# First layer norm's normalisation moved from the vector engine to the scalar engine, with a per-row shift column and two new semaphores

A Trainium2 kernel in raw Bass, reviewed for correctness before it was run.

## The reference

~~~python
import numpy as np
import jax
import jax.numpy as jnp
def _softmax(x, axis=-1):
    return jax.nn.softmax(x, axis=axis)
def _gelu(x):
    return jax.nn.gelu(x, approximate=True)
def _silu(x):
    return jax.nn.silu(x)
def _sigmoid(x):
    return jax.nn.sigmoid(x)
def _layernorm(x, axis=-1, eps=1e-05):
    m = jnp.mean(x, axis=axis, keepdims=True)
    v = jnp.var(x, axis=axis, keepdims=True)
    return (x - m) / jnp.sqrt(v + eps)
def _scatter_add(tgt, idx, src, axis=0):
    return tgt.at[idx].add(src)
def _segment_sum(src, seg, n):
    return jax.ops.segment_sum(src, seg, n)
kernel_name = 'mk_xattn_ffn_d1_seqx_r8_cc98d9'
def setup_inputs(seed: int=0):
    np.random.seed(seed)
    _w = jnp.asarray
    def _rec_inputs():
        import jax
        import jax.numpy as jnp
        _rk = jax.random.key(seed)
        x = 7.22e-05 + 1 * jax.random.normal(jax.random.fold_in(_rk, 1), (64, 64, 256), jnp.float32)
        _lenS = 64 - jax.random.randint(jax.random.fold_in(_rk, 7), (64,), 0, max(1, 64 // 4) + 1, jnp.int32)
        _lenS2 = 64 - jax.random.randint(jax.random.fold_in(_rk, 8), (64,), 0, max(1, 64 // 4) + 1, jnp.int32)
        _ctx_512P = jax.random.normal(jax.random.fold_in(_rk, 11), (64, 16, 64), jnp.float32)
        _ctx_512c = jax.random.dirichlet(jax.random.fold_in(_rk, 511), 0.3 * jnp.ones((16,), jnp.float32), (64, 64))
        _ctx_512t = jnp.einsum('bsk,bkd->bsd', _ctx_512c, _ctx_512P)
        _ctx_512t = _ctx_512t * jax.lax.rsqrt(jnp.mean(jnp.square(_ctx_512t)) + 1e-12) * 0.953939
        ctx_512 = -0.000514642 + 1.00011 * (_ctx_512t + 0.3 * jax.random.normal(jax.random.fold_in(_rk, 611), (64, 64, 64), jnp.float32))
        return (x, ctx_512)
    x, ctx_512 = _rec_inputs()
    def _L0_xattn_setup():
        import jax, jax.numpy as jnp
        import numpy as np
        B, S, H, NH, L = (2, 256, 256, 16, 64)
        HD = H // NH
        key = jax.random.key(seed)
        k1, k2, k3, k4, k5 = jax.random.split(key, 5)
        scale = 0.02
        return {'q': jax.random.normal(k1, (B, S, H), dtype=jnp.float32), 'latent_kv': jax.random.normal(k2, (B, S, L), dtype=jnp.float32), 'Wq': jax.random.normal(k3, (H, H), dtype=jnp.float32) * scale, 'Wkv_expand': jax.random.normal(k4, (2 * H, L), dtype=jnp.float32) * scale, 'Wout': jax.random.normal(k5, (H, H), dtype=jnp.float32) * scale}
    _L0_xattn_all = _L0_xattn_setup()
    _L0_xattn_in = {k: v for k, v in _L0_xattn_all.items() if k in ('Wq', 'Wkv_expand', 'Wout')}
    del _L0_xattn_all
    def _L0_ffn_setup():
        import jax, jax.numpy as jnp
        import numpy as np
        from jax import lax
        B, S, H = (1, 256, 256)
        E, I, TOP_K = (64, 64, 8)
        SHARED_I = 64
        key = jax.random.key(seed)
        ks = jax.random.split(key, 8)
        sc = 0.02
        return {'hidden_states': jax.random.normal(ks[0], (B, S, H), jnp.float32), 'router_w': jax.random.normal(ks[1], (E, H), jnp.float32) * sc, 'gate_up_proj': jax.random.normal(ks[2], (E, 2 * I, H), jnp.float32) * sc, 'down_proj': jax.random.normal(ks[3], (E, H, I), jnp.float32) * sc, 'shared_gate_w': jax.random.normal(ks[4], (SHARED_I, H), jnp.float32) * sc, 'shared_up_w': jax.random.normal(ks[5], (SHARED_I, H), jnp.float32) * sc, 'shared_down_w': jax.random.normal(ks[6], (H, SHARED_I), jnp.float32) * sc, 'shared_expert_gate_w': jax.random.normal(ks[7], (1, H), jnp.float32) * sc}
    _L0_ffn_all = _L0_ffn_setup()
    _L0_ffn_in = {k: v for k, v in _L0_ffn_all.items() if k in ('router_w', 'gate_up_proj', 'down_proj', 'shared_gate_w', 'shared_up_w', 'shared_down_w', 'shared_expert_gate_w')}
    del _L0_ffn_all
    return {'x': x, 'ctx_512': ctx_512, 'L0_xattn_Wq': _L0_xattn_in['Wq'], 'L0_xattn_Wkv_expand': _L0_xattn_in['Wkv_expand'], 'L0_xattn_Wout': _L0_xattn_in['Wout'], 'L0_ffn_router_w': _L0_ffn_in['router_w'], 'L0_ffn_gate_up_proj': _L0_ffn_in['gate_up_proj'], 'L0_ffn_down_proj': _L0_ffn_in['down_proj'], 'L0_ffn_shared_gate_w': _L0_ffn_in['shared_gate_w'], 'L0_ffn_shared_up_w': _L0_ffn_in['shared_up_w'], 'L0_ffn_shared_down_w': _L0_ffn_in['shared_down_w'], 'L0_ffn_shared_expert_gate_w': _L0_ffn_in['shared_expert_gate_w']}
def reference(x, ctx_512, L0_xattn_Wq, L0_xattn_Wkv_expand, L0_xattn_Wout, L0_ffn_router_w, L0_ffn_gate_up_proj, L0_ffn_down_proj, L0_ffn_shared_gate_w, L0_ffn_shared_up_w, L0_ffn_shared_down_w, L0_ffn_shared_expert_gate_w):
    import jax
    import jax.numpy as jnp
    def _L0_xattn_ref(q, latent_kv, Wq, Wkv_expand, Wout):
        import jax, jax.numpy as jnp
        import numpy as np
        B, S, H, NH, L = (2, 256, 256, 16, 64)
        HD = H // NH
        b, sq, _ = q.shape
        sk = latent_kv.shape[1]
        qp = q @ Wq.T
        kv = latent_kv @ Wkv_expand.T
        k, v = jnp.split(kv, 2, axis=-1)
        qh = qp.reshape(b, sq, NH, HD).transpose(0, 2, 1, 3)
        kh = k.reshape(b, sk, NH, HD).transpose(0, 2, 1, 3)
        vh = v.reshape(b, sk, NH, HD).transpose(0, 2, 1, 3)
        inv_sqrt_d = 1.0 / jnp.sqrt(jnp.float32(HD))
        scores = jnp.einsum('bhqd,bhkd->bhqk', qh, kh) * inv_sqrt_d
        causal = jnp.tril(jnp.ones((sq, sk), dtype=bool))
        scores = jnp.where(causal, scores, jnp.finfo(scores.dtype).min)
        attn = jax.nn.softmax(scores, axis=-1)
        out = jnp.einsum('bhqk,bhkd->bhqd', attn, vh)
        out = out.transpose(0, 2, 1, 3).reshape(b, sq, H)
        return out @ Wout.T
    def _L0_ffn_ref(hidden_states, router_w, gate_up_proj, down_proj, shared_gate_w, shared_up_w, shared_down_w, shared_expert_gate_w):
        import jax, jax.numpy as jnp
        import numpy as np
        from jax import lax
        B, S, H = (1, 256, 256)
        E, I, TOP_K = (64, 64, 8)
        SHARED_I = 64
        b, s, h_dim = hidden_states.shape
        h = hidden_states.reshape(-1, h_dim)
        T = h.shape[0]
        shared = jnp.dot(jax.nn.silu(jnp.dot(h, shared_gate_w.T)) * jnp.dot(h, shared_up_w.T), shared_down_w.T)
        shared = jax.nn.sigmoid(jnp.dot(h, shared_expert_gate_w.T)) * shared
        logits = jnp.dot(h, router_w.T)
        probs = jax.nn.softmax(logits.astype(jnp.float32), axis=-1)
        top_vals, top_idx = lax.top_k(probs, TOP_K)
        top_vals = top_vals / jnp.sum(top_vals, axis=-1, keepdims=True)
        top_vals = top_vals.astype(h.dtype)
        comb = jnp.zeros((T, E), h.dtype).at[jnp.arange(T)[:, None], top_idx].add(top_vals)
        def body(acc, xs):
            wgu, wd, w_e = xs
            g, u = jnp.split(jnp.dot(h, wgu.T), 2, axis=-1)
            eo = jnp.dot(jax.nn.silu(g) * u, wd.T)
            return (acc + eo * w_e[:, None], None)
        expert_out, _ = lax.scan(body, jnp.zeros_like(h), (gate_up_proj, down_proj, comb.T))
        return (expert_out + shared).reshape(b, s, h_dim)
    x = x + _L0_xattn_ref(_layernorm(x, axis=-1), ctx_512, L0_xattn_Wq, L0_xattn_Wkv_expand, L0_xattn_Wout)
    x = x + _L0_ffn_ref(_layernorm(x, axis=-1), L0_ffn_router_w, L0_ffn_gate_up_proj, L0_ffn_down_proj, L0_ffn_shared_gate_w, L0_ffn_shared_up_w, L0_ffn_shared_down_w, L0_ffn_shared_expert_gate_w)
    return x
_drawn_inputs = setup_inputs
def setup_inputs(seed=0):
    import zlib
    import numpy as np
    out = dict(_drawn_inputs(seed))
    spreads = {}
    factors = {'L0_xattn_Wq': 33.541,
     'L0_ffn_router_w': 8.0,
     'L0_ffn_gate_up_proj': 8.0,
     'L0_ffn_down_proj': 8.0,
     'L0_ffn_shared_gate_w': 8.0,
     'L0_ffn_shared_up_w': 8.0,
     'L0_ffn_shared_down_w': 8.0,
     'L0_ffn_shared_expert_gate_w': 8.0}
    for name, (base, spread) in spreads.items():
        noise = np.random.default_rng([zlib.crc32(name.encode()), seed]).standard_normal(out[name].shape)
        drawn = base * np.exp(spread * noise) if base else spread * noise
        out[name] = jnp.asarray(drawn.astype(out[name].dtype))
    for name, factor in factors.items():
        out[name] = (out[name] * factor).astype(out[name].dtype)
    return out
~~~

## The kernel before

This version passed the check below.

Parts that the change does not touch are left out, as marked.

~~~python
from contextlib import ExitStack
import concourse.bass as bass
from concourse import mybir
F32 = mybir.dt.float32
BF16 = mybir.dt.bfloat16
I32 = mybir.dt.int32
U32 = mybir.dt.uint32
ALU = mybir.AluOpType
ACT = mybir.ActivationFunctionType
AX = mybir.AxisListType
P = 128
SEQ = 64
D = 256
KC = D // P
L = 64
NH, HD = 16, 16
HP = NH // 2
TOKENS = 64 * SEQ
NB = TOKENS // P
E, I, TOPK = 64, 64, 8
LN_EPS = 1e-5
SCORE_SCALE = HD ** -0.5
PVW = 2 * HD + 2
W8 = I + 1 + I + E
ROW = D + 2
HB = NB // 2
REGION = HB + 1
SPARE = E * REGION
TH = -(-(HB * TOPK + E - 1) // 8) * 8
TILES = 2 * TH
PAIRS = TILES // 2
NP = 4
SUM_FROM = PAIRS // 2 + 8
SUM_TO = SUM_FROM + 4 * HB
NS = 8
PAD_FROM = HB + 6
NOWHERE = 1 << 20
LN_EXP_SET = 6
MASKED = -1e30
REMOVED = -3e38
C_IDENT, C_UPPER, C_CAUSAL, C_EXPERT, C_REGION = 0, P, 2 * P, 2 * P + 4 * SEQ, 2 * P + 4 * SEQ + E
C_WIDTH = C_REGION + E
def build(nc, x, ctxT, wq, wk, wv, wo, w8, sd, wgu, wd, consts, out):
    xf = x.rearrange("b s d -> (b s) d")
    of = out.rearrange("b s d -> (b s) d")
    dispatch = [nc.dram_tensor(f"dispatch{h}", [(SPARE + 1) * P, ROW], F32, kind="Internal").ap() for h in range(2)]
    results = nc.dram_tensor("results", [TOKENS * TOPK, D], F32, kind="Internal").ap()
    with ExitStack() as es:
        def sb(name, shape, dt=F32):
            return es.enter_context(nc.sbuf_tensor(name, shape, dt))
        def sem(name):
            return es.enter_context(nc.semaphore(name))
        ps = es.enter_context(nc.psum_tensor("ps", [P, 8, 512], F32))
        X = sb("X", [P, NB, D])
        WGU = sb("WGU", [P, E, KC, 2 * I])
        WD = sb("WD", [P, E, D])
        H2 = sb("H2", [P, 2 * TOPK * ROW])
        WQ = sb("WQ", [P, KC, D])
        WO = sb("WO", [P, KC, D])
        WE = sb("WE", [P, KC, W8])
        wide = sb("wide", [P, 4 * D + 2 * KC * P + 2 * HP * PVW])
        SM = sb("SM", [P, 4, 4, SEQ])
        PT = sb("PT", [P, HP, P])
# ... lines 64 to 70 left out
        expertno = sb("expertno", [P, E])
        regionrow = sb("regionrow", [P, E])
        places = sb("places", [P, TOPK], I32)
        junk = sb("junk", [P, TOPK, E], BF16)
        maskb = sb("maskb", [P, E], BF16)
        msum = sb("msum", [P, E], BF16)
        msum0 = sb("msum0", [P, E], BF16)
        small = sb("small", [P, 408])
        used = [0]
        def operand(n):
            used[0] += n
            return wide[:, used[0] - n:used[0]]
        xh = operand(D)
        xhT = operand(D).rearrange("p (c t) -> p c t", c=KC)
        qT = operand(D).rearrange("p (c t) -> p c t", c=KC)
        attn = operand(D).rearrange("p (h a d) -> p h a d", h=HP, a=2)
        kM = operand(2 * KC * P).rearrange("p (a t) -> p a t", a=2 * KC)
        VBD = operand(2 * HP * PVW).rearrange("p (b h c) -> p b h c", b=2, h=HP)
        up = WD[L:P].rearrange("p e d -> p (e d)")
        WK = up[:, 0:512].rearrange("p (a m) -> p a m", a=2 * KC)
        WV = up[:, 512:768].rearrange("p (a m) -> p a m", a=2)
        CTX = up[:, 768:1024].rearrange("p (s t) -> p s t", s=2)
        SD = up[:, 1024:1280]
        hsT = up[:, 1280:1408]
        at = [0]
        def cut(n):
            at[0] += n
            return small[:, at[0] - n:at[0]]
        st1, st2 = cut(6), cut(6)
        mv1 = cut(4).rearrange("p (s c) -> p s c", s=2)
        mv2 = cut(2)
        ln1, ln2, rstd1, rstd2, eps, one = cut(1), cut(1), cut(2), cut(1), cut(1), cut(1)
        mx, rden = cut(NH), cut(NH)
        top, dtop, ew, idxf, posf = cut(8), cut(8), cut(8), cut(8), cut(8)
        wsum, rsum = cut(1), cut(1)
        idx = cut(8).bitcast(U32)
        posi_ = cut(2 * TOPK).bitcast(I32)
        posi = posi_.rearrange("p (s k) -> p s k", s=2)
        result_at = posi_.rearrange("p (s t) -> p s t", t=2)
        row_weight = cut(2 * TOPK).rearrange("p (s t) -> p s t", t=2)
        eg, hs = cut(I + 1), cut(I)
        pose, rep = cut(E), cut(E)
        h2x = H2[:, :].rearrange("p (s k c) -> p s k c", s=2, k=TOPK)
        stage = SM[:, :, :, :].rearrange("p a b c -> p (a b c)")
        xt = wide[:, 0:NP * 2 * ROW].rearrange("p (s t c) -> p s t c", s=NP, t=2)
        eo = H2[:, NP * 2 * ROW:NP * 2 * (ROW + D)].rearrange("p (s t c) -> p s t c", s=NP, t=2)
        xTs = PT[:, :, :].rearrange("p (s t k) r -> p s t k r", s=2, t=2)
        smf = SM[:, :, :, :].rearrange("p a b c -> p (a b c)")
        gate = smf[:, 0:4 * I].rearrange("p (s t c) -> p s t c", s=2, t=2)
        hid = smf[:, 4 * I:8 * I].rearrange("p (s t c) -> p s t c", s=2, t=2)
        hTs = smf[0:I, 8 * I:8 * I + 4 * P].rearrange("p (s t r) -> p s t r", s=2, t=2)
        padrow = sb("padrow", [1, 2, E], I32)
        padding = sb("padding", [P, ROW])
        cin = kM[0:E, 0, 0:8]
        cii = kM[0:E, 1, 0:8].bitcast(I32)
        colb = sb("colb", [E, 4], BF16)
        tilei = WQ[0:E, :, :].rearrange("p a b -> p (a b)")[:, 0:TH].bitcast(I32)
        tilef = WQ[0:E, :, :].rearrange("p a b -> p (a b)")[:, TH:2 * TH]
        rowf = [xh[0:1, 0:TH], xhT[0:1, :, :].rearrange("p a b -> p (a b)")[:, 0:TH]]
        geb = attn[0:E, :, :, :].rearrange("p a b c -> p (a b c)")[:, 0:TH].bitcast(BF16).rearrange(
            "p (h t) -> p h t", h=2)
        etab = WE[0:1, :, :].rearrange("p a b -> p (a b)")[:, 0:TILES].bitcast(I32)
        rtab = WO[0:1, :, :].rearrange("p a b -> p (a b)")[:, 0:TILES].bitcast(I32)
        res0 = H2[:, 0:TOPK * D].rearrange("p (h k d) -> p h k d", h=2, k=TOPK)
        totals = [attnT[:, :, :].rearrange("p a b -> p (a b)"), h2T[:, :, :].rearrange("p a b -> p (a b)")]
        res = WGU[:, :, :, :].rearrange("p e k m -> p (e k m)").rearrange("p (s k d) -> p s k d", s=NS, k=TOPK)
        S_ps = ps[:, 0:4, 0:256].rearrange("p r (a t) -> p r a t", a=4)
        k_ps = ps[:, 0, :].rearrange("p (a t) -> p a t", a=2 * KC)
        wo_ps = ps[:, 1, 0:D]
        q_ps = ps[:, 2, 0:D].rearrange("p (c t) -> p c t", c=KC)
        xT_ps = ps[:, 3, 0:D].rearrange("p (c t) -> p c t", c=KC)
        hsT_ps = ps[0:I, 3, 0:P]
        v_ps = ps[:, 4, 0:D].rearrange("p (b m) -> p b m", b=2)
        aT_ps = ps[:, 5, 0:D].rearrange("p (c t) -> p c t", c=KC)
        pv_ps = ps[:, 5, 0:HP * PVW].rearrange("p (h c) -> p h c", h=HP)
        PT_ps = [ps[:, b, :].rearrange("p (j t) -> p j t", j=4) for b in (5, 7)]
        pre_ps = ps[:, 6, 0:E]
        cnt_ps = ps[0:1, 6, E:2 * E]
        sd_ps = ps[:, 6, 0:D]
        h2T_ps = ps[:, 7, 0:D].rearrange("p (c t) -> p c t", c=KC)
        g8_ps = ps[:, 7, 0:W8]
        g_ps, sg_ps, u_ps, lg_ps = (g8_ps[:, 0:I], g8_ps[:, I:I + 1], g8_ps[:, I + 1:2 * I + 1], g8_ps[:, 2 * I + 1:W8])
        consts_in = sem("consts_in")
        weights_in = sem("weights_in")
        experts_in = sem("experts_in")
        x_in = [sem("x_in0"), sem("x_in1")]
        ctx_in = [sem("ctx_in0"), sem("ctx_in1")]
        zeroed = sem("zeroed")
        SETUP = 12
        setup = sem("setup")
        places_made = sem("places_made")
        (stats1_done, var1_ready, ln1_done, rstd1_ready, xh_ready, xhT_made, xhT_ready, k_made, k_ready, v_made,
         v_ready, q_made, q_ready, s_made, mx_ready, sm_ready, p_ready, pt_made, pt_ready, pv_made, rden_ready,
         an_ready, attnT_made, attnT_ready, wo_made, x1_ready, stats2_done, var2_ready, ln2_done, rstd2_ready,
         h2_ready, h2c_ready, h2T_made, h2T_ready, g8_made, top_ready, rep_ready, dtop_ready, mask_ready, idx_ready,
         idxf_ready, ew_ready, rsum_ready, w_ready, eg_ready, egl_ready, egs_ready, hsg_ready, hs_ready, pre_made,
         hsT_made, hsT_ready, sd_made, resid_ready, pose_ready, posf_ready, pos_ready, msum_ready, place_ready) = (
            sem(n) for n in (
                "stats1_done var1_ready ln1_done rstd1_ready xh_ready xhT_made xhT_ready k_made k_ready v_made "
                "v_ready q_made q_ready s_made mx_ready sm_ready p_ready pt_made pt_ready pv_made rden_ready "
                "an_ready attnT_made attnT_ready wo_made x1_ready stats2_done var2_ready ln2_done rstd2_ready "
                "h2_ready h2c_ready h2T_made h2T_ready g8_made top_ready rep_ready dtop_ready mask_ready idx_ready "
                "idxf_ready ew_ready rsum_ready w_ready eg_ready egl_ready egs_ready hsg_ready hs_ready pre_made "
                "hsT_made hsT_ready sd_made resid_ready pose_ready posf_ready pos_ready msum_ready place_ready").split())
        dispatched = [sem("dispatched0"), sem("dispatched1")]
        counts_made, tab_step, tab_ready, ends_made, rows_made, tileno_ready = (
            sem(n) for n in "counts_made tab_step tab_ready ends_made rows_made tileno_ready".split())
        spare_in, pads_in = sem("spare_in"), [sem("pads_in0"), sem("pads_in1")]
        halved, half_counts, padrow_ready, padding_ready = (
            sem(n) for n in "halved half_counts padrow_ready padding_ready".split())
        xt_in = [sem(f"xt_in{s}") for s in range(NP)]
        scattered = [sem(f"scattered{s}") for s in range(NP)]
        xT_made, xT_ready, tags_ready, gu_made, gate_ready, hid_ready, hT_made, hT_ready, eo_made, eo_ready = (
            sem(n) for n in
            "xT_made xT_ready tags_ready gu_made gate_ready hid_ready hT_made hT_ready eo_made eo_ready".split())
        res_in = [sem(f"res_in{s}") for s in range(NS)]
        res0_in = [sem("res0_in0"), sem("res0_in1")]
        quarter_done, quarter_added = sem("quarter_done"), sem("quarter_added")
        red_done, out_ready = sem("red_done"), sem("out_ready")
        out_in = [sem("out_in0"), sem("out_in1")]
        block = es.enter_context(nc.Block())
        def steps(eng, step, second=None):
            for i in range(5):
                step(i, i % 2)
            with eng.Fori(5, HB + 1 - (2 - 1), 2) as i:
                step(i, 1)
                step(i + 1, 0)
            for i in range(HB + 1, HB + 5):
                if i == HB + 3 and second:
                    step = second
# ... lines 201 to 206 left out
        passed = {}
        def apart(eng):
            if eng not in passed:
                passed[eng] = sem(f"passed{len(passed)}")
# ... lines 211 to 241 left out
        def _(sp):
# ... lines 243 to 248 left out
            def load_context(i, s):
                if there(i):
                    if not early(i, 2):
                        sp.wait_ge(v_made, i - 1)
                    sp.dma_start(CTX[:, s, :], ctxT[i]).then_inc(ctx_in[s], 16)
            def load(i, s):
# ... lines 255 to 268 left out
            EPB = E // 8
# ... lines 270 to 354 left out
        def _(pe):
            pe.wait_ge(setup, SETUP)
            pe.wait_ge(weights_in, 16 * 6)
            def transpose_xh(i):
                if there(i):
                    pe.wait_ge(xh_ready, i + 1)
                    pe.wait_ge(sm_ready, i)
                    for c in range(KC):
                        t = pe.transpose(xT_ps[:, c, :], xh[:, c * P:(c + 1) * P], ident[:, :])
                    t.then_inc(xhT_made, 1)
            def project_k(i, s):
                if there(i):
                    pe.wait_ge(ctx_in[s], block_count(i, s))
                    for a in range(2 * KC):
                        t = pe.matmul(k_ps[:, a, :], WK[:, a, :], CTX[:, s, :], start=True, stop=True)
                    t.then_inc(k_made, 1)
            def project_v(i, s):
                if there(i):
                    pe.wait_ge(v_ready, i)
                    apart(pe)
                    for b in range(2):
                        for a in range(2):
                            t = pe.matmul(v_ps[a * SEQ:(a + 1) * SEQ, b, :], CTX[:, s, b * SEQ:(b + 1) * SEQ],
                                          WV[:, a, :], start=True, stop=True)
                    t.then_inc(v_made, 1)
            def project_q(i):
                if there(i):
                    pe.wait_ge(xhT_ready, i + 1)
                    for c in range(KC):
                        for kc in range(KC):
# ... lines 385 to 387 left out
            def scores(i):
                if there(i):
                    pe.wait_ge(q_ready, i + 1)
                    pe.wait_ge(k_ready, i + 1)
                    if not (isinstance(i, int) and i < 2):
                        pe.wait_ge(x1_ready, i - 1)
# ... lines 394 to 467 left out
            def transpose_hs(i):
                if there(i):
                    pe.wait_ge(hs_ready, i + 1)
                    pe.wait_ge(xhT_ready, min(i + 4, NB) if isinstance(i, int) else i + 4)
                    apart(pe)
                    pe.transpose(hsT_ps, hs, ident[:, :]).then_inc(hsT_made, 1)
            def shared_down(i):
# ... lines 475 to 536 left out
            def transpose_hidden(m, u):
                if pair_there(m):
                    pe.wait_ge(hid_ready, m + 1)
                    if not early(m, 2):
                        pe.wait_ge(hT_ready, m - 1)
                    apart(pe)
                    for t in range(2):
                        n = pe.transpose(ps[0:I, 4 + u % 2, t * P:(t + 1) * P], hid[:, u % 2, t, :], ident[:, :])
# ... lines 545 to 562 left out
        def _(act):
# ... lines 564 to 566 left out
            def gates(i):
                if there(i):
                    act.wait_ge(g8_made, i + 1)
                    act.wait_ge(hs_ready, i)
                    act.activation(eg, g8_ps[:, 0:I + 1], ACT.Exp, scale=-1.0).then_inc(eg_ready, 1)
                    act.wait_ge(eg_ready, i + 1)
                    act.activation(eg, eg, ACT.Ln, bias=one).then_inc(egl_ready, 1)
                    act.wait_ge(egl_ready, i + 1)
                    act.activation(eg, eg, ACT.Exp, scale=-1.0).then_inc(egs_ready, 1)
            def copy_xhT(i):
                if there(i):
                    act.wait_ge(xhT_made, i + 1)
                    act.wait_ge(q_made, i)
                    act.copy(xhT[:, :, :], xT_ps).then_inc(xhT_ready, 1)
            def copy_k(i):
                if there(i):
                    act.wait_ge(k_made, i + 1)
                    act.wait_ge(s_made, i)
                    act.copy(kM[:, :, :], k_ps).then_inc(k_ready, 1)
            def copy_v(i):
                if there(i):
                    act.wait_ge(v_made, i + 1)
                    act.wait_ge(pv_made, i)
                    for a in range(2):
# ... lines 591 to 602 left out
                    act.wait_ge(q_made, i + 1)
                    act.copy(qT[:, :, :], q_ps).then_inc(q_ready, 1)
            def choice_weights(i):
                if there(i):
                    act.wait_ge(dtop_ready, i + 1)
                    act.wait_ge(w_ready, i)
                    act.activation(ew, dtop, ACT.Exp, accum_out=wsum).then_inc(ew_ready, 1)
            def copy_hsT(i):
                if there(i):
                    act.wait_ge(hsT_made, i + 1)
                    act.wait_ge(sd_made, i)
                    act.copy(hsT, hsT_ps).then_inc(hsT_ready, 1)
            def copy_p(i):
                if there(i):
                    for h in range(2):
                        act.wait_ge(pt_made, i * 2 + 1 + h)
                        if h == 0:
                            act.wait_ge(pv_made, i)
                        act.copy(PT[:, 4 * h:4 * h + 4, :], PT_ps[h]).then_inc(pt_ready, 1)
            def copy_h2T(i):
                if there(i):
                    act.wait_ge(h2T_made, i + 1)
                    act.wait_ge(g8_made, i)
                    act.copy(h2T[:, :, :], h2T_ps).then_inc(h2T_ready, 1)
            def rstd_1(i, s):
                if there(i):
                    act.wait_ge(var1_ready, i + 1)
                    act.wait_ge(rstd1_ready, i)
                    act.activation(ln1, mv1[:, s, 1:2], ACT.Ln, bias=eps).then_inc(ln1_done, 1)
                    act.wait_ge(ln1_done, i + 1)
                    act.activation(rstd1[:, s:s + 1], ln1, ACT.Exp, scale=-0.5).then_inc(rstd1_ready, 1)
            def rstd_2(i):
                if there(i):
                    act.wait_ge(var2_ready, i + 1)
                    act.wait_ge(rstd2_ready, i)
                    act.activation(ln2, mv2[:, 1:2], ACT.Ln, bias=eps).then_inc(ln2_done, 1)
                    act.wait_ge(ln2_done, i + 1)
                    act.activation(rstd2, ln2, ACT.Exp, scale=-0.5).then_inc(rstd2_ready, 1)
            def repeat_h2(i, s):
                if there(i):
                    act.wait_ge(h2_ready, i + 1)
                    act.copy(h2x[:, s, 1:TOPK, 0:D],
                             h2x[:, s, 0:1, 0:D].broadcast_to([P, TOPK - 1, D])).then_inc(h2c_ready, 1)
            def exponentials(i):
                if there(i):
                    act.wait_ge(sm_ready, i + 1)
                    act.activation(SM[:, :, :, :], SM[:, :, :, :], ACT.Exp, scale=SCORE_SCALE).then_inc(p_ready, 1)
            def step(i, s):
                gates(i - 3)
                copy_xhT(i)
                copy_v(i - 1)
                copy_k(i)
                choice_weights(i - 3)
                copy_attnT(i - 2)
                copy_hsT(i - 3)
                copy_q(i)
                copy_p(i - 1)
                rstd_2(i - 2)
                rstd_1(i + 2, s)
                copy_h2T(i - 2)
                repeat_h2(i - 2, s)
                exponentials(i)
            rstd_1(0, 0)
            rstd_1(1, 1)
            steps(act, step)
            def gate_silu(m, u):
                if pair_there(m):
                    act.wait_ge(gu_made, m + 1)
                    if not early(m, 2):
                        act.wait_ge(hid_ready, m - 1)
                    gu = ps[:, 2 + u % 2, 0:4 * I].rearrange("p (t c) -> p t c", t=2)
                    act.activation(gate[:, u % 2, :, :], gu[:, :, 0:I], ACT.Silu).then_inc(gate_ready, 1)
            def copy_hiddenT(m, u):
                if pair_there(m):
                    act.wait_ge(hT_made, m + 1)
                    if not early(m, 2):
                        act.wait_ge(eo_made, m - 1)
                    act.copy(hTs[:, u % 2, :, :],
                             ps[0:I, 4 + u % 2, 0:2 * P].rearrange("p (t r) -> p t r", t=2)).then_inc(hT_ready, 1)
            def weigh_result(m, u):
                if pair_there(m):
                    act.wait_ge(eo_made, m + 1)
                    act.wait_ge(tags_ready, m + 1)
                    if isinstance(m, int) and m == 0:
                        act.wait_ge(dispatched[1], NB // 2 * 16 * TOPK)
                    if not early(m, NP):
                        act.wait_ge(scattered[u % NP], slot_count(m, u % NP) - 32)
                    for t in range(2):
                        n = act.activation(eo[:, u % NP, t, :], ps[:, 6 + u % 2, t * D:(t + 1) * D], ACT.Copy,
                                           scale=row_weight[:, u, t:t + 1])
                    n.then_inc(eo_ready, 1)
            def pair_step(m, u):
                gate_silu(m - 1, (u + 7) % 8)
                copy_hiddenT(m - 2, (u + 6) % 8)
                weigh_result(m - 3, (u + 5) % 8)
            pair_steps(act, pair_step)
# ... lines 699 to 706 left out
        def _(pool):
            pool.iota(places[:, :], [[1, TOPK]], base=0, channel_multiplier=TOPK).then_inc(places_made, 1)
            pool.wait_ge(setup, SETUP)
            def scatter_rows(i, s, h):
                if there(i):
                    pool.wait_ge(dispatched[s], dispatched_count(i, s))
                    pool.wait_ge(places_made, i + 1)
                    apart(pool)
                    pool.tensor_copy(h2x[:, s, :, D + 1].bitcast(I32), places[:, :]).then_inc(place_ready, 1)
                    pool.wait_ge(place_ready, i + 1)
                    apart(pool)
                    pool.tensor_scalar(places[:, :], places[:, :], float(P * TOPK), None, ALU.add).then_inc(places_made, 1)
                    pool.wait_ge(posf_ready, i + 1)
                    apart(pool)
                    pool.tensor_copy(posi[:, s, :], posf).then_inc(pos_ready, 1)
                    pool.wait_ge(h2c_ready, i + 1)
                    pool.wait_ge(w_ready, i + 1)
                    pool.wait_ge(pos_ready, i + 1)
                    apart(pool)
                    for k in range(TOPK):
                        pool.indirect_dma_start(dispatch[h], bass.IndirectOffsetOnAxis(posi[:, s, k:k + 1], 0),
# ... lines 728 to 738 left out
            def scatter_results(m, u):
                if pair_there(m):
                    pool.wait_ge(tags_ready, m + 1)
                    pool.wait_ge(eo_ready, m + 1)
                    apart(pool)
                    for t in range(2):
                        pool.indirect_dma_start(results, bass.IndirectOffsetOnAxis(result_at[:, u, t:t + 1], 0),
# ... lines 746 to 750 left out
        @block.vector
        def _(dve):
            dve.memset(padding[:, 0:D + 1], 0.0).then_inc(padding_ready, 1)
            dve.memset(padding[:, D + 1:D + 2].bitcast(I32), NOWHERE).then_inc(padding_ready, 1)
            dve.memset(VBD[:, :, :, :], 0.0).then_inc(zeroed, 1)
            dve.memset(eps, LN_EPS).then_inc(setup, 1)
            dve.memset(one, 1.0).then_inc(setup, 1)
            dve.memset(onesb[:, :], 1.0).then_inc(setup, 1)
            dve.memset(msum[:, :], 0.0).then_inc(setup, 1)
            dve.wait_ge(zeroed, 1)
            dve.memset(VBD[0:SEQ, :, :, 2 * HD:2 * HD + 1], 1.0).then_inc(setup, 1)
            dve.memset(VBD[SEQ:P, :, :, 2 * HD + 1:PVW], 1.0).then_inc(setup, 1)
            dve.wait_ge(consts_in, 16)
            dve.tensor_copy(ident[:, :], stage[:, C_IDENT:C_IDENT + P]).then_inc(setup, 1)
            dve.tensor_copy(identb[:, :], stage[:, C_IDENT:C_IDENT + P]).then_inc(setup, 1)
            dve.tensor_copy(upperb[:, :], stage[:, C_UPPER:C_UPPER + P]).then_inc(setup, 1)
            dve.tensor_copy(causalb[:, :], stage[:, C_CAUSAL:C_CAUSAL + 4 * SEQ]).then_inc(setup, 1)
            dve.tensor_copy(expertno[:, :], stage[:, C_EXPERT:C_EXPERT + E]).then_inc(setup, 1)
            dve.tensor_copy(regionrow[:, :], stage[:, C_REGION:C_REGION + E]).then_inc(setup, 1)
            dve.wait_ge(setup, SETUP)
            def stats_1(i, s):
                if there(i):
                    dve.wait_ge(x_in[s], block_count(i, s))
                    dve.wait_ge(var1_ready, i)
                    if not (isinstance(i, int) and i < 2):
                        dve.wait_ge(xh_ready, i - 1)
                    apart(dve)
                    dve.bn_stats(st1, X[:, i, :]).then_inc(stats1_done, 1)
                    dve.wait_ge(stats1_done, i + 1)
                    apart(dve)
                    dve.bn_aggr(mv1[:, s, :], st1).then_inc(var1_ready, 1)
            def normalise_1(i, s):
                if there(i):
                    dve.wait_ge(rstd1_ready, i + 1)
                    dve.wait_ge(xhT_made, i)
                    dve.tensor_scalar(xh[:, :], X[:, i, :], mv1[:, s, 0:1], rstd1[:, s:s + 1], ALU.subtract,
                                      ALU.mult).then_inc(xh_ready, 1)
            def row_max(i):
                if there(i):
                    dve.wait_ge(s_made, i + 1)
                    dve.tensor_reduce(mx.rearrange("p (r a) -> p r a", r=4), S_ps, AX.X, ALU.max).then_inc(mx_ready, 1)
            def subtract_max(i):
                if there(i):
                    dve.wait_ge(mx_ready, i + 1)
                    dve.wait_ge(pt_made, i * 2)
                    dve.tensor_tensor(SM[:, :, :, :], S_ps,
                                      mx.rearrange("p (r a) -> p r a", r=4).unsqueeze(3).broadcast_to([P, 4, 4, SEQ]),
                                      ALU.subtract).then_inc(sm_ready, 1)
            def divide(i):
                if there(i):
                    dve.wait_ge(pv_made, i + 1)
                    rd = rden.rearrange("p (h a) -> p h a", h=HP)
                    dve.reciprocal(rd, pv_ps[:, :, 2 * HD:PVW]).then_inc(rden_ready, 1)
                    dve.wait_ge(rden_ready, i + 1)
                    dve.wait_ge(attnT_made, i)
                    dve.tensor_tensor(attn[:, :, :, :], pv_ps[:, :, 0:2 * HD].rearrange("p h (a d) -> p h a d", a=2),
                                      rd.unsqueeze(3).broadcast_to([P, HP, 2, HD]), ALU.mult).then_inc(an_ready, 1)
            def route(i):
                if there(i):
                    dve.wait_ge(eg_ready, i + 1)
                    apart(dve)
                    dve.max(top, lg_ps).then_inc(top_ready, 1)
                    dve.wait_ge(top_ready, i + 1)
                    apart(dve)
                    dve.match_replace(rep, top, lg_ps, REMOVED).then_inc(rep_ready, 1)
                    dve.tensor_scalar(dtop, top, top[:, 0:1], None, ALU.subtract).then_inc(dtop_ready, 1)
                    dve.wait_ge(rep_ready, i + 1)
                    dve.wait_ge(pre_made, i)
# ... lines 819 to 822 left out
            def shared_hidden(i):
                if there(i):
                    dve.wait_ge(egs_ready, i + 1)
                    dve.wait_ge(hsT_made, i)
                    dve.scalar_tensor_tensor(hs, eg[:, 0:I], eg[:, I:I + 1], g_ps, ALU.mult,
                                             ALU.mult).then_inc(hsg_ready, 1)
                    dve.wait_ge(hsg_ready, i + 1)
                    dve.tensor_tensor(hs, hs, u_ps, ALU.mult).then_inc(hs_ready, 1)
            def add_attention(i):
                if there(i):
                    dve.wait_ge(wo_made, i + 1)
                    dve.tensor_tensor(X[:, i, :], X[:, i, :], wo_ps, ALU.add).then_inc(x1_ready, 1)
            def stats_2(i):
                if there(i):
                    dve.wait_ge(x1_ready, i + 1)
                    apart(dve)
                    dve.bn_stats(st2, X[:, i, :]).then_inc(stats2_done, 1)
                    dve.wait_ge(stats2_done, i + 1)
                    apart(dve)
                    dve.bn_aggr(mv2, st2).then_inc(var2_ready, 1)
            def weigh(i, s):
                if there(i):
                    dve.wait_ge(ew_ready, i + 1)
                    dve.reciprocal(rsum, wsum).then_inc(rsum_ready, 1)
                    dve.wait_ge(rsum_ready, i + 1)
                    dve.tensor_scalar(h2x[:, s, :, D], ew, rsum, None, ALU.mult).then_inc(w_ready, 1)
            def place(i, s):
                if there(i):
# ... lines 851 to 857 left out
                        dve.tensor_copy(msum0[:, :], msum[:, :]).then_inc(halved, 1)
                        dve.wait_ge(halved, 1)
                        dve.memset(msum[:, :], 0.0).then_inc(halved, 1)
                        dve.wait_ge(halved, 2)
                    dve.tensor_tensor(pose, pre_ps, regionrow[:, :], ALU.add).then_inc(pose_ready, 1)
                    dve.wait_ge(pose_ready, i + 1)
                    dve.wait_ge(idxf_ready, i + 1)
                    dve.wait_ge(pos_ready, i)
                    for k in range(TOPK):
                        t = dve.scalar_tensor_tensor(junk[:, k, :], expertno[:, :], idxf[:, k:k + 1], pose, ALU.is_equal,
                                                     ALU.mult, accum_out=posf[:, k:k + 1])
                    t.then_inc(posf_ready, 1)
            def normalise_2(i, s):
                if there(i):
                    dve.wait_ge(rstd2_ready, i + 1)
                    dve.wait_ge(dispatched[s], dispatched_count(i, s))
                    dve.tensor_scalar(h2x[:, s, 0, 0:D], X[:, i, :], mv2[:, 0:1], rstd2, ALU.subtract,
                                      ALU.mult).then_inc(h2_ready, 1)
            def add_shared(i):
                if there(i):
                    dve.wait_ge(sd_made, i + 1)
                    dve.tensor_tensor(X[:, i, :], X[:, i, :], sd_ps, ALU.add).then_inc(resid_ready, 1)
            def step(i, s):
                route(i - 3)
                shared_hidden(i - 3)
                weigh(i - 3, 1 - s)
                place(i - 3, 1 - s)
                add_attention(i - 2)
                stats_2(i - 2)
                stats_1(i + 2, s)
                normalise_2(i - 2, s)
                normalise_1(i + 1, 1 - s)
                row_max(i)
                subtract_max(i)
                add_shared(i - 3)
                divide(i - 1)
            stats_1(0, 0)
            stats_1(1, 1)
            normalise_1(0, 0)
            steps(dve, step)
            dve.wait_ge(counts_made, 1)
            dve.tensor_tensor(padrow[:, 1, :], ps[0:1, 1, 0:E], regionrow[0:1, :], ALU.add).then_inc(padrow_ready, 1)
            dve.tensor_scalar(cin[:, 0:2], ps[0:E, 0, 0:2], float(P - 1), None, ALU.add).then_inc(tab_step, 1)
            dve.wait_ge(tab_step, 1)
            dve.tensor_copy(cii[:, 0:2], cin[:, 0:2]).then_inc(tab_step, 1)
            dve.wait_ge(tab_step, 2)
            dve.tensor_scalar(cii[:, 2:4], cii[:, 0:2], 7, None, ALU.arith_shift_right).then_inc(tab_step, 1)
            dve.wait_ge(tab_step, 3)
            dve.tensor_copy(colb[:, 0:2], cii[:, 2:4]).then_inc(tab_step, 1)
            dve.wait_ge(tab_step, 4)
            dve.tensor_scalar(colb[:, 2:4], colb[:, 0:2], -1.0, float(REGION), ALU.mult, ALU.add).then_inc(tab_step, 1)
            dve.wait_ge(ends_made, 1)
            dve.wait_ge(tileno_ready, 1)
            dve.tensor_copy(cin[:, 2:4], ps[0:E, 2, 0:2])
            dve.tensor_copy(tilef, tilei).then_inc(tab_step, 1)
            dve.wait_ge(tab_step, 6)
            dve.tensor_scalar(geb[:, 0, :], tilef, cin[:, 2:3], None, ALU.is_ge)
            dve.tensor_scalar(geb[:, 1, :], tilef, cin[:, 3:4], None, ALU.is_ge).then_inc(tab_step, 1)
            dve.wait_ge(rows_made, 1)
            dve.tensor_scalar(etab[:, :], ps[0:1, 3, 0:TILES], float(E - 1), None, ALU.min)
            for h in range(2):
                dve.tensor_tensor(rowf[h], ps[0:1, 4, h * TH:(h + 1) * TH], tilef[0:1, :], ALU.add).then_inc(tab_step, 1)
                dve.wait_ge(tab_step, 8 + h)
                t = dve.tensor_scalar(rtab[:, h * TH:(h + 1) * TH], rowf[h], float(SPARE), None, ALU.min)
            t.then_inc(tab_ready, 1)
            def copy_rowsT(m, u):
                if pair_there(m):
                    dve.wait_ge(xT_made, m + 1)
                    if not early(m, 2):
                        dve.wait_ge(gu_made, m - 1)
                    dve.tensor_copy(xTs[:, u % 2, :, :, :],
                                    ps[:, u % 2, :].rearrange("p (t k r) -> p t k r", t=2, k=KC)).then_inc(xT_ready, 1)
            def copy_tags(m, u):
                if pair_there(m):
# ... lines 932 to 934 left out
                    if not early(m, 2 * NP):
                        dve.wait_ge(scattered[u % NP], slot_count(m, u % NP) - 64)
                    apart(dve)
                    dve.tensor_copy(row_weight[:, u, :], xt[:, u % NP, :, D])
                    dve.tensor_copy(result_at[:, u, :], xt[:, u % NP, :, D + 1].bitcast(I32)).then_inc(tags_ready, 1)
            def hidden(m, u):
                if pair_there(m):
# ... lines 942 to 945 left out
                    dve.tensor_tensor(hid[:, u % 2, :, :], gate[:, u % 2, :, :], gu[:, :, I:2 * I],
                                      ALU.mult).then_inc(hid_ready, 1)
            def pair_step(m, u):
                copy_rowsT(m, u)
                copy_tags(m, u)
                hidden(m - 1, (u + 7) % 8)
            def sum_quarter(m, u):
# ... lines 953 to 955 left out
                if q == 0:
                    dve.wait_ge(res0_in[h], (m - SUM_FROM) * 4 + (u // 4 + 1) * 16)
                apart(dve)
                dve.tensor_reduce(totals[0][:, cols], res0[:, h, :, q * (D // 4):(q + 1) * (D // 4)].rearrange("p k d -> p d k"), AX.X,
                                  ALU.add).then_inc(quarter_done, 1)
# ... lines 961 to 973 left out
_OUTS = [((64, 64, 256), 'float32')]
def kernel(**inputs):
# ... lines 976 to 992 left out
    consts[:, C_CAUSAL:C_CAUSAL + 4 * SEQ] = np.tile(np.triu(np.full((SEQ, SEQ), MASKED), 1), (2, 4))
# ... lines 994 to 1010 left out
    args = [nc.dram_tensor(n, v.shape, _mybir.dt.from_np(v.dtype), kind="ExternalInput").ap()
            for n, v in arrays.items()]
    for i, (shape, dtype) in enumerate(_OUTS):
        args.append(nc.dram_tensor(f"out_{i}_dram", shape, _mybir.dt.from_np(np.dtype(dtype)), kind="ExternalOutput").ap())
# ... lines 1015 to 1018 left out
~~~

## The change

The change takes the 256-wide first normalisation off the vector engine, which carries most of the work in each block step, and gives it to the scalar engine. `rstd_1` now also produces `negmean1` (minus the mean) and `shift1` (minus the mean times the reciprocal deviation), both per row. The scalar engine then writes `xh` with one `ACT.Identity` activation, using `rstd1` as scale and `shift1` as bias. Two semaphores, `negmean1_ready` and `shift1_ready`, order the new small steps, and `xh_ready` is now incremented by the scalar engine.

~~~diff
--- before.py
+++ after.py
@@ -98,12 +98,12 @@
             return small[:, at[0] - n:at[0]]
         st1, st2 = cut(6), cut(6)
         mv1 = cut(4).rearrange("p (s c) -> p s c", s=2)
         mv2 = cut(2)
-        ln1, ln2, rstd1, rstd2, eps, one = cut(1), cut(1), cut(2), cut(1), cut(1), cut(1)
+        ln1, ln2, rstd1, rstd2, eps, one, shift1 = cut(1), cut(1), cut(2), cut(1), cut(1), cut(1), cut(2)
         mx, rden = cut(NH), cut(NH)
         top, dtop, ew, idxf, posf = cut(8), cut(8), cut(8), cut(8), cut(8)
-        wsum, rsum = cut(1), cut(1)
+        wsum, rsum, negmean1 = cut(1), cut(1), cut(1)
         idx = cut(8).bitcast(U32)
         posi_ = cut(2 * TOPK).bitcast(I32)
         posi = posi_.rearrange("p (s k) -> p s k", s=2)
         result_at = posi_.rearrange("p (s t) -> p s t", t=2)
@@ -158,16 +158,16 @@
         zeroed = sem("zeroed")
         SETUP = 12
         setup = sem("setup")
         places_made = sem("places_made")
-        (stats1_done, var1_ready, ln1_done, rstd1_ready, xh_ready, xhT_made, xhT_ready, k_made, k_ready, v_made,
+        (negmean1_ready, shift1_ready, stats1_done, var1_ready, ln1_done, rstd1_ready, xh_ready, xhT_made, xhT_ready, k_made, k_ready, v_made,
          v_ready, q_made, q_ready, s_made, mx_ready, sm_ready, p_ready, pt_made, pt_ready, pv_made, rden_ready,
          an_ready, attnT_made, attnT_ready, wo_made, x1_ready, stats2_done, var2_ready, ln2_done, rstd2_ready,
          h2_ready, h2c_ready, h2T_made, h2T_ready, g8_made, top_ready, rep_ready, dtop_ready, mask_ready, idx_ready,
          idxf_ready, ew_ready, rsum_ready, w_ready, eg_ready, egl_ready, egs_ready, hsg_ready, hs_ready, pre_made,
          hsT_made, hsT_ready, sd_made, resid_ready, pose_ready, posf_ready, pos_ready, msum_ready, place_ready) = (
             sem(n) for n in (
-                "stats1_done var1_ready ln1_done rstd1_ready xh_ready xhT_made xhT_ready k_made k_ready v_made "
+                "negmean1_ready shift1_ready stats1_done var1_ready ln1_done rstd1_ready xh_ready xhT_made xhT_ready k_made k_ready v_made "
                 "v_ready q_made q_ready s_made mx_ready sm_ready p_ready pt_made pt_ready pv_made rden_ready "
                 "an_ready attnT_made attnT_ready wo_made x1_ready stats2_done var2_ready ln2_done rstd2_ready "
                 "h2_ready h2c_ready h2T_made h2T_ready g8_made top_ready rep_ready dtop_ready mask_ready idx_ready "
                 "idxf_ready ew_ready rsum_ready w_ready eg_ready egl_ready egs_ready hsg_ready hs_ready pre_made "
@@ -630,8 +630,20 @@
                     act.wait_ge(rstd1_ready, i)
                     act.activation(ln1, mv1[:, s, 1:2], ACT.Ln, bias=eps).then_inc(ln1_done, 1)
                     act.wait_ge(ln1_done, i + 1)
                     act.activation(rstd1[:, s:s + 1], ln1, ACT.Exp, scale=-0.5).then_inc(rstd1_ready, 1)
+                    act.activation(negmean1, mv1[:, s, 0:1], ACT.Copy, scale=-1.0).then_inc(negmean1_ready, 1)
+                    act.wait_ge(rstd1_ready, i + 1)
+                    act.wait_ge(negmean1_ready, i + 1)
+                    act.activation(shift1[:, s:s + 1], negmean1, ACT.Copy, scale=rstd1[:, s:s + 1]).then_inc(
+                        shift1_ready, 1)
+            def normalise_1(i, s):
+                if there(i):
+                    act.wait_ge(shift1_ready, i + 1)
+                    act.wait_ge(xhT_made, i)
+                    apart(act)
+                    act.activation(xh[:, :], X[:, i, :], ACT.Identity, bias=shift1[:, s:s + 1],
+                                   scale=rstd1[:, s:s + 1]).then_inc(xh_ready, 1)
             def rstd_2(i):
                 if there(i):
                     act.wait_ge(var2_ready, i + 1)
                     act.wait_ge(rstd2_ready, i)
@@ -657,14 +669,16 @@
                 copy_hsT(i - 3)
                 copy_q(i)
                 copy_p(i - 1)
                 rstd_2(i - 2)
+                normalise_1(i + 1, 1 - s)
                 rstd_1(i + 2, s)
                 copy_h2T(i - 2)
                 repeat_h2(i - 2, s)
                 exponentials(i)
             rstd_1(0, 0)
             rstd_1(1, 1)
+            normalise_1(0, 0)
             steps(act, step)
             def gate_silu(m, u):
                 if pair_there(m):
                     act.wait_ge(gu_made, m + 1)
@@ -778,14 +792,8 @@
                     dve.bn_stats(st1, X[:, i, :]).then_inc(stats1_done, 1)
                     dve.wait_ge(stats1_done, i + 1)
                     apart(dve)
                     dve.bn_aggr(mv1[:, s, :], st1).then_inc(var1_ready, 1)
-            def normalise_1(i, s):
-                if there(i):
-                    dve.wait_ge(rstd1_ready, i + 1)
-                    dve.wait_ge(xhT_made, i)
-                    dve.tensor_scalar(xh[:, :], X[:, i, :], mv1[:, s, 0:1], rstd1[:, s:s + 1], ALU.subtract,
-                                      ALU.mult).then_inc(xh_ready, 1)
             def row_max(i):
                 if there(i):
                     dve.wait_ge(s_made, i + 1)
                     dve.tensor_reduce(mx.rearrange("p (r a) -> p r a", r=4), S_ps, AX.X, ALU.max).then_inc(mx_ready, 1)
@@ -885,16 +893,14 @@
                 add_attention(i - 2)
                 stats_2(i - 2)
                 stats_1(i + 2, s)
                 normalise_2(i - 2, s)
-                normalise_1(i + 1, 1 - s)
                 row_max(i)
                 subtract_max(i)
                 add_shared(i - 3)
                 divide(i - 1)
             stats_1(0, 0)
             stats_1(1, 1)
-            normalise_1(0, 0)
             steps(dve, step)
             dve.wait_ge(counts_made, 1)
             dve.tensor_tensor(padrow[:, 1, :], ps[0:1, 1, 0:E], regionrow[0:1, :], ALU.add).then_inc(padrow_ready, 1)
             dve.tensor_scalar(cin[:, 0:2], ps[0:E, 0, 0:2], float(P - 1), None, ALU.add).then_inc(tab_step, 1)
~~~

## The check

The check is the build for the chip, then a run in the instruction-level simulator with its race detector on. The run must end, and the outputs must be finite and agree with the reference within bounds. The ways it can end:

A. it passes
B. a data race: two accesses to the same memory (SBUF, PSUM or DRAM) that nothing orders, a PSUM bank conflict among them
C. a semaphore race: a wait that different increments can meet, or an increment or clear that is not ordered with a wait and can change what the wait sees
D. deadlock or hang: instructions wait on each other for ever, whether the build finds the cycle, the simulator stops, or the run times out
E. NaN or inf turns up in an output or on the way
F. wrong values: finite, but they differ from the reference by more than the check allows
G. a read of memory that was never written or still holds another tile's data, or an access out of bounds
H. the build refuses the kernel: no space, an operand or instruction that the hardware rules do not allow, or a check of the builder such as low-precision accumulation
I. the chip stops the program with an error

## The review, before the run

The main risk is an ordering that used to come free from vector program order and must now cross engines. Each buffer is taken in turn.

**`X[:, i, :]`.** The scalar engine reads it without waiting on `x_in`. It has waited `var1_ready, i + 1` in `rstd_1(i)`, which follows `bn_stats`, which follows `dve.wait_ge(x_in[s], ...)`. `add_attention(i)` overwrites the block after `wo_made, i + 1`. That descends from scores(i), `q_ready`, `xhT_ready`, `xhT_made` and so `xh_ready, i + 1`. Ordered both ways.

**`xh`.** `act.wait_ge(xhT_made, i)` holds the write until block i-1 is transposed. The transpose waits `xh_ready, i + 1`. After the loop the vector engine reuses `xh` as `rowf[0]`, behind `counts_made` and `rows_made`. PE increments those after its last transpose of `xh`. Safe.

**`mv1[:, s, :]`.** `stats_1(i)` waits `xh_ready, i - 1`, so normalise_1(i-2) is complete. It follows `shift1`(i-2), and hence both reads of that slot. Safe.

**`rstd1` and `shift1`, two slots.** `rstd_1(i)` rewrites slot i%2 after `var1_ready, i + 1`. That implies `xh_ready, i - 1`, so normalise_1(i-2) has finished reading. Safe.

**`negmean1`, one column.** This deserves the least trust. In the loop, normalise_1(i+1) waits `shift1_ready, i + 2` just before `rstd_1(i+2)` rewrites the column. In the prologue, `rstd_1(1, 1)` follows `rstd_1(0, 0)` with no wait on `shift1_ready`. However, `act.wait_ge(ln1_done, i + 1)` stands before the rewrite, and that Ln was issued after shift1(0). The old kernel already lets a later completion cover an earlier instruction on the same engine. Only the second half of `eo` in `weigh_result` increments `eo_ready`, and `cin[:, 2:4]` is covered by the `tilef` copy's increment. Closed.

**Implied orderings removed.** PE used to learn vector progress from `xh_ready`. It still waits `sm_ready, i`, from `subtract_max(i-1)`, which stood later in the same vector step and so covers at least as much. The vector engine loses its waits on `rstd1_ready` and `xhT_made`. `row_max` waits `s_made`, `subtract_max` waits `pt_made`, and `route` waits `eg_ready`, which follows the previous `choice_weights`. None needed the lost waits. The new code touches no PSUM bank. `scores` still waits `q_ready`, `k_ready` and `x1_ready` itself.

**Deadlock.** In scalar step i, `normalise_1(i + 1)` needs `shift1_ready` = i+2, produced in step i-1, and `xhT_made` = i+1, which `copy_xhT(i)` has already awaited. Vector `stats_1(i + 2)` needs `xh_ready` = i+1 from scalar step i-1. Everything ahead of it there, up to `rstd_2(i-3)`, needs vector work of step i-1 or earlier. The old `normalise_1` stood behind `normalise_2(i-3)`, which already needed that `rstd_2`, so no new cycle reaches PE. In the prologue, normalise_1(0) gives `xh_ready` = 1 before vector step 0 asks for it in `stats_1(2)`.

**Counts.** Each of the three semaphores gets one increment per block, 32 in all, matching waits of i+1. Only the scalar engine increments them.

**Space and operands.** The cuts of `small` total 399 of 408 columns, against 396 before. Visible semaphores stay under the 256 on the core, of which some are reserved. `Copy` with a pointer scale is already used in `weigh_result`; pointer bias is used by the Ln calls. The register-held index into `X` is new for the scalar engine's visible phase-one code, but the vector engine uses it in the same loop. The Trainium skill's "ScalarE: Activation LUTs" lists identity among functions present in every table set. `apart` is partly hidden, but three other engines use it and it only needs a semaphore per engine.

**Numerics.** `x*rstd - mean*rstd` in fp32 differs by rounding from `(x-mean)*rstd`. Means are small for unit-normal rows, so cancellation is negligible.

A 92%, B 3%, C 0.5%, D 1.5%, E 0.3%, F 1%, G 0.3%, H 1.2%, I 0.2%

Forecast: A

## The result

The version passed the check.

## Which parts matter

Each of these was run through the same check:

- the change without its part at lines 782 to 787 (from `def normalise_1(i, s):`) of the kernel before: passed the check

## Why

The pass agrees with the printed code. Each needed order that the printed lines show, and that vector program order used to give, now has a semaphore wait behind it.

**Producing the shift.** In `rstd_1`, `shift1` reads two columns written just before it on the same engine. The line `act.wait_ge(rstd1_ready, i + 1)` covers the scale operand, and `act.wait_ge(negmean1_ready, i + 1)` covers the input. Without the `negmean1_ready` wait, nothing printed would wait for the input's write to complete. Without the `rstd1_ready` wait, the scale column would rest on the `negmean1_ready` wait, which is on an instruction issued after the Exp (neither was run).

**`shift1` and `rstd1`, two columns each.** The prologue calls `rstd_1(0, 0)`, then `rstd_1(1, 1)`, then `normalise_1(0, 0)`. A one-column `shift1` would be rewritten with block 1's shift before block 0 is normalised, so block 0 would not get its own shift (not run). In the loop, slot i%2 is rewritten only after `act.wait_ge(var1_ready, i + 1)`. The vector engine reaches that increment only after `dve.wait_ge(xh_ready, i - 1)`, so normalise_1(i-2) has finished reading.

**`mv1`.** The new `negmean1` copy also reads it. The same `xh_ready, i - 1` wait covers that read: the copy precedes `shift1`(i-2) through `negmean1_ready`, and `shift1`(i-2) precedes normalise_1(i-2) through `shift1_ready`.

**`negmean1`, one column.** In the loop `normalise_1(i + 1, 1 - s)` stands before `rstd_1(i + 2, s)` and waits `shift1_ready, i + 2`. The last reader is therefore finished before the rewrite. In the prologue no such wait stands between the two `rstd_1` calls. There the order comes from in-order execution, with `act.wait_ge(ln1_done, i + 1)` on an Ln issued after the first reader.

**`xh`.** `act.wait_ge(xhT_made, i)` keeps the write off the block still being transposed. PE reads after `pe.wait_ge(xh_ready, i + 1)`, now met only by the scalar engine. PE also lost indirect knowledge of vector progress, but `pe.wait_ge(sm_ready, i)` supplies it. `subtract_max(i-1)` stands after the old position of `normalise_1(i)` in the same vector step.

**`X`.** The scalar read follows `x_in` through `stats_1`, `var1_ready` and `rstd_1`. `add_attention(i)` overwrites the block only after `wo_made, i + 1`, which descends from that block's `xh_ready`.

**No cycle.** `copy_xhT(i)` stands before `normalise_1(i + 1, 1 - s)` in the scalar step and already awaits `xhT_made` = i+1. Had the prologue's `normalise_1(0, 0)` been deleted without its scalar twin, the scalar engine would have stopped in `copy_xhT(0)`. PE would have stopped ahead of it on `xh_ready`, with nobody to increment it (not run).

**Numbers.** `x*rstd + (-mean*rstd)` equals `(x-mean)*rstd` up to fp32 rounding. The result was within bounds; no error figure is shown.

The run with a part left out keeps the vector engine's old `normalise_1` definition, which nothing calls any more. Its pass shows only that the definition is dead code, and tests none of the orderings above. The evidence also does not settle whether the detector accepts the prologue's `negmean1` reuse because of the `ln1_done` wait or because one engine runs in order. `there` is not printed, and `steps` and `apart` are printed only in part.

## On a chip

The simulator pass does not show that the table set active during this phase serves `ACT.Identity` on the chip. The Trainium skill, "ScalarE: Activation LUTs", says a function missing from the active set gives wrong values without a fault, but it lists identity among the cheap functions present in every set. No run shown measures the kernel's time on the chip or the error of the new form there.

## The review in hindsight

The forecast of A was right. The deciding steps were tracing each small column to its last reader and asking which orders had come free from vector program order.

On the second question, the review noted that PE "still waits `sm_ready, i`, from `subtract_max(i-1)`, which stood later in the same vector step". That closes one race that such a move can open.

It also singled out `negmean1` in the prologue, the one reuse with no wait on its reader's own semaphore. It closed that with the `ln1_done` wait and older examples of the same pattern in the kernel. The pass agrees, but does not isolate which of these the detector relied on.

The deadlock argument went through scalar step i-1 up to `rstd_2(i-3)` and found only vector work from earlier steps. That holds on the printed lines. No real flaw stands out; the claim that no instruction needed the lost vector waits was checked only where the code is printed.

## What to carry to other kernels

When an instruction moves to another engine, list what its waits and its place in program order gave to its neighbours, and for each order still needed find what gives it now, or add a semaphore. Check small per-row columns in the prologue separately from the loop, because calls there may run in a different order and need one more slot. Before every value read back on the same engine, have a wait that covers its write, or an explicit drain: the Trainium skill's "VectorE: DVE Perf Modes" reports stale reads of a just-written scalar operand when no semaphore stands between.
